# A change to a kernel

A Trainium2 kernel in raw Bass. Each change is traced through the code before it is run; then its result is given, and at the end why.

## The inputs

From the reference program:

~~~python
kernel_name = 'mk_vit_tower_d1_tok_img1024_r4_26cbeb'
~~~

The reference program's inputs, by name, type and shape:

~~~text
x: float32 [32, 3, 112, 112]
L0_tok_W: float32 [256, 768]
L0_tok_b: float32 [256]
L0_attn_w_attn: float32 [256, 768]
L0_attn_w_proj: float32 [256, 256]
L0_attn_lambda_q1: float32 [8]
L0_attn_lambda_q2: float32 [8]
L0_attn_lambda_k1: float32 [8]
L0_attn_lambda_k2: float32 [8]
L0_attn_gamma: float32 [16]
L0_ffn_Wg: float32 [16, 256]
L0_ffn_We_gate: float32 [16, 128, 256]
L0_ffn_We_up: float32 [16, 128, 256]
L0_ffn_We_down: float32 [16, 256, 128]
L0_ffn_Ws_gate: float32 [512, 256]
L0_ffn_Ws_up: float32 [512, 256]
L0_ffn_Ws_down: float32 [256, 512]
L0_ffn_Wsg: float32 [1, 256]
~~~

## The kernel

This version passes the check below. Parts that the changes do not touch are left out, as marked.

~~~python
from contextlib import ExitStack
import concourse.bass as bass
from concourse import mybir
F32 = mybir.dt.float32
F32R = mybir.dt.float32r
BF16 = mybir.dt.bfloat16
I32 = mybir.dt.int32
U32 = mybir.dt.uint32
ALU = mybir.AluOpType
ACT = mybir.ActivationFunctionType
AX = mybir.AxisListType
IMAGES, S, D, PIX = 32, 49, 256, 768
TOK = IMAGES * S
TT = 2 * S
NT = TOK // TT
WTP = 3
KP = PIX // 128
KD = D // 128
HP = 8
VW = 34
SLOT = 64
PARTS = 6
QPART = (0, 0, 1, 1, 0, 2)
KPART = (0, 1, 0, 1, 2, 0)
CHUNK = 4 * S
NCHUNK = TOK // CHUNK
E, TOPK, HID, SH_HID = 16, 2, 128, 512
BLK = 128
NBLK = (TOK * TOPK + E * (BLK - 1)) // BLK
YR = 8
SH = 8 * S
NSH = TOK // SH
SH1 = 2
SB = SH_HID // 128
EGU = E * KD * 2 * HID
WE = EGU + E * D
SGU = SB * KD * 2 * HID
WSH = SGU + SB * D
STG = 1024
EPS = 1e-5
LAMBDA_INIT = 0.8 - 0.6
BIG = -1e30
C_ID = 0
C_UP = C_ID + 128
C_ONE = C_UP + 128
C_SEL = C_ONE + 128
C_MASK = C_SEL + 128
C_RESET = C_MASK + S
C_IOTA = C_RESET + E * NT
C_BLK = C_IOTA + E
C_END = C_BLK + NBLK
# ... lines 52 to 64 left out
def build(nc, xt, wt, tb, wa, wp, gam, lam, wg, we, wsh, cst, out):
    ctx = ExitStack()
    with ctx:
        V, A, T, G, SP = nc.vector, nc.scalar, nc.tensor, nc.gpsimd, nc.sync
        def sem(name):
            return ctx.enter_context(nc.semaphore(name))
        def bc(ap, shape):
            return ap.broadcast_to(shape)
        slots_x = nc.dram_tensor("slots_x", (NBLK * BLK, D), F32, kind="Internal").ap()
        slots_y = nc.dram_tensor("slots_y", (NBLK * BLK, D), F32, kind="Internal").ap()
        h2_dram = nc.dram_tensor("h2_dram", (TOK, D), F32, kind="Internal").ap()
        acc_dram = nc.dram_tensor("acc_dram", (TOK, D), F32, kind="Internal").ap()
        def keep(name, shape, dt=F32):
            return ctx.enter_context(nc.sbuf_tensor(name, shape, dt))
        cs = keep("cs", [128, C_END])
        ident = cs[:, C_ID:C_ID + 128]
        hn2 = keep("hn2", [TT, NT, D])
        hn2T_h = keep("hn2T_h", [128, KD, TOK], F32R)
        hn2T_l = keep("hn2T_l", [128, KD, TOK], F32R)
        logits = keep("logits", [TT, NT, E + 1])
# ... lines 85 to 92 left out
        def ea(name, shape, dt=F32):
            return early.enter_context(nc.sbuf_tensor(name, shape, dt))
# ... lines 95 to 98 left out
        wp_h = ea("wp_h", [128, 2, D], F32R)
        wp_l = ea("wp_l", [128, 2, D], F32R)
        wg_sb = ea("wg_sb", [128, KD, E + 1])
# ... lines 102 to 119 left out
        def fa(name, shape, dt=F32):
            return first.enter_context(nc.sbuf_tensor(name, shape, dt))
# ... lines 122 to 138 left out
        parts = ea("parts", [128, 4, 3, CHUNK], BF16)
        rest = [ea(f"rest{n}", [128, CHUNK]) for n in range(2)]
# ... lines 141 to 144 left out
        PT = [ea(f"PT{n}", [TT, 4, 128]) for n in range(2)]
        rz = ea("rz", [128, 8])
        on = ea("on", [128, 8, 16])
# ... lines 148 to 157 left out
        ao = ea("ao", [128, 2, HP, 16])
        aT_h = ea("aT_h", [128, 2, 2, S], F32R)
        aT_l = ea("aT_l", [128, 2, 2, S], F32R)
        h2 = [ea(f"h2{n}", [TT, D]) for n in range(2)]
        hn2w = [ea(f"hn2w{n}", [TT, D]) for n in range(2)]
        st2 = ea("st2", [TT, 6])
        mv2 = ea("mv2", [TT, 2])
        ve2 = ea("ve2", [TT, 1])
        ln2 = ea("ln2", [TT, 1])
        q0 = ea("q0", [TT, 1])
        q1 = ea("q1", [TT, 1])
        q2 = ea("q2", [TT, 1])
        q3 = ea("q3", [TT, 1])
        rs2 = ea("rs2", [TT, 1])
        h2T = ea("h2T", [128, KD, TT])
        early.close()
        def la(name, shape, dt=F32):
            return ctx.enter_context(nc.sbuf_tensor(name, shape, dt))
# ... lines 176 to 186 left out
        def ma(name, shape, dt=F32):
            return middle.enter_context(nc.sbuf_tensor(name, shape, dt))
# ... lines 189 to 224 left out
        bank = [ctx.enter_context(nc.psum_tensor(f"bank{n}", [128, 512], F32)) for n in range(8)]
# ... lines 226 to 243 left out
        qk_made, part0, rest1, part1, part2 = (sem(n) for n in ("qk_made", "part0", "rest1", "part1", "part2"))
# ... lines 245 to 252 left out
        ao_done, ao_turned, aT_hi, aT_lo, projected = (
            sem(n) for n in ("ao_done", "ao_turned", "aT_hi", "aT_lo", "projected"))
        h2_done, st2_done, mv2_done, ve2_done, ln2_done, q0_done = (
            sem(n) for n in ("h2_done", "st2_done", "mv2_done", "ve2_done", "ln2_done", "q0_done"))
        hn2_kept = sem("hn2_kept")
        newton2, hn2_done, hn2_turned, h2T_done, h2T_hi, h2T_lo = (
            sem(n) for n in ("newton2", "hn2_done", "hn2_turned", "h2T_done", "h2T_hi", "h2T_lo"))
        gated, logit_done = sem("gated"), sem("logit_done")
# ... lines 261 to 280 left out
        def need(eng, s, value):
            if isinstance(value, int) and value <= 0:
                return
            eng.wait_ge(s, value)
        NZ = NBLK * BLK // (128 * 5)
        assert NZ == NT // 2
        NW, NS = WE // STG, WSH // STG
        SPLITS = ((0, 1), (2,), (3, 4), (5,))
        assert NW == SH1 * 6
        def pipeline(eng, steps, count, mod, lead, lag, begin=None):
            def turn(b, q):
                if begin and q == 0:
                    begin(b)
                for ahead, step in steps:
                    if isinstance(b, int) and not 0 <= b + ahead < count:
                        continue
                    step(b + ahead, (q + ahead) % mod)
            for b in range(-lead, 4):
                turn(b, b % mod)
            with eng.Fori(4 // mod, count // mod - 1) as t:
                for q in range(mod):
                    turn(mod * t + q, q)
            for b in range(count - mod, count + lag):
                turn(b, b % mod)
        def embedding(eng, steps):
            pipeline(eng, steps, NT, 2, 1, 2)
        def blocks(eng, steps, begin=None):
            pipeline(eng, steps, NBLK, 4, 1, 2, begin)
        POSTS = {0: [("P", -2)], 1: [("N", -2)], 2: [("G", -2), ("R", -1)], 3: [("A", -1)],
                 4: [("P", -1)], 5: [("N", -1)], 6: [("G", -1), ("R", 0)], 7: [("A", 0)]}
        def attention(eng, steps, qk, post):
            def half(c, k, cc, last):
                for item in steps:
                    if item == "rest":
                        if k < 4 and not last:
                            qk(c + 1, k, 1 - cc)
                        for what, ahead in POSTS.get(k, ()):
                            tile = 2 * c + ahead
                            if not (isinstance(tile, int) and tile < 0):
                                post(what, tile, ahead % 2, c, k, last)
                        continue
                    lag, step = item
                    c_, k_, cc_ = (c, k - lag, cc) if k >= lag else (c - 1, k - lag + 8, 1 - cc)
                    if not (isinstance(c_, int) and c_ < 0) and k_ < 8:
                        step(c_, k_, cc_)
            def chunk(c, cc, last=False):
                for k in range(8):
                    half(c, k, cc, last)
            chunk(0, 0)
            chunk(1, 1)
            with eng.Fori(1, NCHUNK // 2 - 1) as s:
                chunk(2 * s, 0)
                chunk(2 * s + 1, 1)
            chunk(NCHUNK - 2, 0)
            chunk(NCHUNK - 1, 1, last=True)
            half(NCHUNK - 1, 8, 1, True)
            half(NCHUNK - 1, 9, 1, True)
            for what, tile in (("P", NT - 2), ("N", NT - 2), ("G", NT - 2), ("R", NT - 1), ("A", NT - 1),
                               ("P", NT - 1), ("N", NT - 1), ("G", NT - 1)):
                post(what, tile, tile % 2, NCHUNK - 1, 8, True)
        block = ctx.enter_context(nc.Block())
        @block.sync
        def _(sp):
            def row(value):
                return value if isinstance(value, int) else sp.snap(value)
            def load_x(i, b):
                r = row(i * 128)
                need(sp, x_lo, i - 1)
                need(sp, x_hi, i - 1)
                sp.dma_start(xr[b][:].rearrange("p k t -> p (k t)"), xt[bass.ds(r, 128), :]).then_inc(x_in[b], 16)
# ... lines 351 to 391 left out
            def chunk(c, cc, last=False):
                if not last:
                    stack(c + 1, 1 - cc)
                for p in range(2):
                    if not (isinstance(c, int) and c == 0):
                        store_h2(2 * c - 2 + p, p)
                    if not last:
                        load_vx(2 * p, c + 1)
                        load_vx(2 * p + 1, c + 1)
            def store_h2(pair, b):
                r = row(pair * TT)
                sp.wait_ge(h2_done, pair + 1)
                sp.dma_start(h2_dram[bass.ds(r, TT), :], h2[b][:]).then_inc(h2_out[b], 16)
# ... lines 405 to 411 left out
            store_h2(NT - 2, 0)
            store_h2(NT - 1, 1)
            sp.wait_ge(logit_done, NT)
            for b in range(2):
                sp.wait_ge(h2_out[b], 16 * NT // 2)
            def stage(n, b, weights, at):
                at = row(at)
                need(sp, w_lo, n - 2)
                sp.dma_start(stg[b][:], weights[:, bass.ds(at, STG)]).then_inc(stg_in[b], 16)
            def load_h2r(t, b):
                r = row(t * TT)
                need(sp, sh_acc, t - 1)
                sp.dma_start(h2r[b][:], h2_dram[bass.ds(r, TT), :]).then_inc(h2_in[b], 16)
            def store_acc(t, b):
                r = row(t * TT)
                sp.wait_ge(sh_acc, t + 1)
                sp.dma_start(acc_dram[bass.ds(r, TT), :], acc[b][:]).then_inc(acc_out[b], 16)
            def shared_tiles(c, last):
                for tt in range(4):
                    if not (last and tt >= 2):
                        load_h2r(4 * c + tt + 2, tt % 2)
                    store_acc(4 * c + tt, tt % 2)
# ... lines 434 to 443 left out
            def load_block(b, q):
                r = row(b * BLK)
                need(sp, b_turned, b - 3)
                sp.dma_start(bx[q][:], slots_x[bass.ds(r, BLK), :]).then_inc(bx_in[q], 16)
            def store_block(b, q):
                r = row(b * BLK)
                sp.wait_ge(b_ykept, b + 1)
                sp.dma_start(slots_y[bass.ds(r, BLK), :], by[q][:]).then_inc(by_out[q], 16)
# ... lines 452 to 464 left out
            def load_acc(t, par):
                sp.wait_ge(acc_out[par], 16 * (t // 2 + 1))
                need(sp, part_sum, t - 1)
                sp.dma_start(accr[par][:], acc_dram[t * TT:(t + 1) * TT, :]).then_inc(acc_in[par], 16)
            def store_out(t, par):
                sp.wait_ge(fin_done, t + 1)
                sp.dma_start(out[t * TT:(t + 1) * TT, :], fin[par][:]).then_inc(fin_out[par], 16)
# ... lines 472 to 485 left out
        def _(pool):
            def split_lo(i, b):
                pool.wait_ge(x_hi, i + 1)
                need(pool, embedded, i - 1)
                G.tensor_tensor(x_l[b][:], xr[b][:], x_h[b][:].bitcast(F32), ALU.subtract).then_inc(x_lo, 1)
            split_lo(0, 0)
            split_lo(1, 1)
            with pool.Fori(1, NT // 2) as t:
                split_lo(2 * t, 0)
                split_lo(2 * t + 1, 1)
            G.memset(zero[:], 0.0).then_inc(pool_init, 1)
            G.memset(three[:], 3.0).then_inc(pool_init, 1)
            G.memset(woff[:], 0).then_inc(pool_init, 1)
            G.memset(vst[:, :, :, 32:VW], 1.0).then_inc(pool_init, 1)
            for n in range(4):
                G.memset(vx[n][:], 0.0).then_inc(pool_init, 1)
            zx = slots_x.rearrange("(n p r) d -> n p (r d)", p=128, r=5)
            def norm_tile(tile, b):
                pool.wait_ge(att_done, 4 * tile + 4)
                need(pool, ms_done, tile)
                a = att[b][:].rearrange("p i h d -> p (i h) d")
                G.tensor_tensor(sq[:], a, a, ALU.mult).then_inc(sq_done, 1)
                pool.wait_ge(r0_done, tile + 1)
                G.tensor_tensor(nt1[:], r0[:], r0[:], ALU.mult).then_inc(newton, 1)
                pool.wait_ge(newton, 4 * tile + 1)
                G.tensor_tensor(nt2[:], nt1[:], ms2[:], ALU.mult).then_inc(newton, 1)
                pool.wait_ge(newton, 4 * tile + 2)
                G.tensor_tensor(nt3[:], three[:], nt2[:], ALU.subtract).then_inc(newton, 1)
                pool.wait_ge(newton, 4 * tile + 3)
                G.tensor_tensor(rr[:], r0[:], nt3[:], ALU.mult).then_inc(newton, 1)
                pool.wait_ge(newton, 4 * tile + 4)
                need(pool, ao_turned, tile)
                G.tensor_tensor(ao[:].rearrange("p i h d -> p (i h) d"), a,
                                bc(rr[:].unsqueeze(2), [128, 2 * HP, 16]), ALU.mult).then_inc(ao_done, 1)
            pool.wait_ge(pool_init, 8)
            with pool.Fori(0, NZ) as t:
                G.dma_start(zx[bass.ds(t, 1)].rearrange("a p n -> (a p) n"), zero[:]).then_inc(zeroed, 16)
                norm_tile(2 * t, 0)
                norm_tile(2 * t + 1, 1)
            pool.wait_ge(slots_known, 1)
            pool.wait_ge(zeroed, 16 * NZ)
            for k in range(TOPK):
                for i in range(NT):
                    G.indirect_dma_start(out=slots_x, out_offset=bass.IndirectOffsetOnAxis(ap=slot_u[:, k, i:i + 1], axis=0),
                                         in_=hn2[:, i, :], in_offset=None).then_inc(scattered, 16)
            for q in range(4):
                pool.wait_ge(by_out[q], 16 * NBLK // 4)
            for i in range(NT):
                if i >= YR:
                    pool.wait_ge(fin_done, i - YR + 1)
                for k in range(TOPK):
                    G.indirect_dma_start(out=hn2[:, TOPK * (i % YR) + k, :], out_offset=None, in_=slots_y,
                                         in_offset=bass.IndirectOffsetOnAxis(ap=slot_u[:, k, i:i + 1], axis=0)).then_inc(y_in[i % YR], 16)
        @block.scalar
        def _(act):
# ... lines 541 to 554 left out
            def split_wa(i, b):
                if isinstance(i, int) and i == 2:
                    act.wait_ge(wa_in, 16)
                    A.activation(wa_h[:], war[:], ACT.Copy).then_inc(wa_hi, 1)
            def guess(i, b):
# ... lines 560 to 562 left out
                need(act, h_newton, 3 * i - 3)
                A.activation(y1[b][:], ln1[b][:], ACT.Exp, scale=-0.5).then_inc(h_guess, 1)
            def keep_hT(i, b):
                act.wait_ge(hn_turned, i + 1)
                A.activation(hT_h[:, :, bass.ds(i * TT, TT)],
                             bank[4 + b][:, 0:KD * TT].rearrange("p (k t) -> p k t", k=KD), ACT.Copy).then_inc(hT_hi, 1)
            embedding(act, [(1, split_x), (0, guess), (-2, keep_hT), (0, split_wa)])
            act.wait_ge(lam_b, 1)
            A.activation(laml[:], lam2[:], ACT.Exp).then_inc(lam_c, 1)
            act.wait_ge(wp_g, 1)
            A.activation(wp_h[:], wpg[:], ACT.Copy).then_inc(wp_hi, 1)
            def qk(c, m, cc):
                act.wait_ge(qk_made, 4 * c + m + 1)
                need(act, stacked[1 - cc], 192 * (c + cc))
                A.activation(parts[:, m, 0, :], bank[6 + m % 2][:, 0:CHUNK], ACT.Copy,
                             scale=0.125 if m < 2 else 1.0).then_inc(part0, 1)
                act.wait_ge(rest1, 4 * c + m + 1)
                A.activation(parts[:, m, 1, :], rest[m % 2][:], ACT.Copy).then_inc(part1, 1)
            for m in range(4):
                qk(0, m, 0)
            act.wait_ge(pool_init, 8)
            for i in range(NT):
                act.wait_ge(v_made, i + 1)
                A.activation(vst[:, i, :, 0:32], bank[4 + i % 2][0:TT, 0:D].rearrange("p (h n) -> p h n", h=HP),
                             ACT.Copy).then_inc(v_kept, 1)
            def exp_half(c, k, cc):
                u, b = 8 * c + k, k % 2
                act.wait_ge(turned, u + 1)
                need(act, weighed, u - 1)
                A.activation(PT[b][:].rearrange("p a t -> p (a t)"), bank[2 + b][0:TT, :], ACT.Exp).then_inc(exped, 1)
            def post(what, tile, b, c, k, last):
                if what == "R":
                    act.wait_ge(ms2_done, tile + 1)
                    A.activation(lnr[:], ms2[:], ACT.Ln).then_inc(ln_done, 1)
                    act.wait_ge(ln_done, tile + 1)
                    need(act, newton, 4 * tile)
                    A.activation(r0[:], lnr[:], ACT.Exp, scale=-0.5).then_inc(r0_done, 1)
                elif what == "A":
                    act.wait_ge(ao_turned, tile + 1)
                    need(act, projected, tile)
                    A.activation(aT_h[:], bank[6][:, 0:256].rearrange("p (i j t) -> p j i t", i=2, j=2)[:, :, :, 0:S],
                                 ACT.Copy).then_inc(aT_hi, 1)
                elif what == "P":
                    act.wait_ge(ve2_done, tile + 1)
                    A.activation(ln2[:], ve2[:], ACT.Ln).then_inc(ln2_done, 1)
                    act.wait_ge(ln2_done, tile + 1)
                    need(act, newton2, 4 * tile)
                    A.activation(q0[:], ln2[:], ACT.Exp, scale=-0.5).then_inc(q0_done, 1)
                elif what == "N":
                    act.wait_ge(hn2_done, tile + 1)
                    A.activation(hn2[:, bass.ds(tile, 1), :].rearrange("p a n -> p (a n)"), hn2w[b][:], ACT.Copy).then_inc(hn2_kept, 1)
                    act.wait_ge(hn2_turned, tile + 1)
                    need(act, h2T_lo, tile)
                    need(act, gated, tile)
                    A.activation(h2T[:].rearrange("p k t -> p (k t)"), bank[6][:, 0:KD * TT], ACT.Copy).then_inc(h2T_done, 1)
            attention(act, [(1, exp_half), "rest"], qk=qk, post=post)
            act.wait_ge(gate_diff, 1)
            A.activation(ed[:], dl[:], ACT.Exp).then_inc(e_exp, 1)
            A.activation(ez[:], logits[:, :, E], ACT.Exp, scale=-1.0).then_inc(e_exp, 1)
            def split_hi(n, b, dst):
                act.wait_ge(stg_in[b], 16 * ((n - b) // 3 + 1) if isinstance(n, int) else 16 * (n + 1))
                A.activation(dst, stg[b][:], ACT.Copy).then_inc(w_hi, 1)
            for n in range(NS):
                split_hi(n, n, wsh_h[:, n * STG:(n + 1) * STG])
# ... lines 627 to 640 left out
            def block_hi(b, q):
                par = q % 2
                act.wait_ge(b_turned, b + 1)
                need(act, b_gu, b - 1)
                A.activation(bxT_h[par][:].rearrange("p k t -> p (k t)"), bank[par][:, 0:D], ACT.Copy).then_inc(b_hi, 1)
            def block_silu(b, q):
                par = q % 2
                act.wait_ge(b_gu, b + 1)
                need(act, b_h, b - 1)
                A.activation(bsg[par][:], bank[2 + par][:, 0:HID], ACT.Silu).then_inc(b_silu, 1)
            def block_hhi(b, q):
                par = q % 2
                act.wait_ge(b_hturned, b + 1)
                need(act, b_y, b - 1)
                A.activation(bhT_h[par][:], bank[4 + par][:, 0:BLK], ACT.Copy).then_inc(b_hhi, 1)
            def block_keep(b, q):
                act.wait_ge(b_y, b + 1)
                need(act, by_out[q], 4 * b - 4 * q)
                A.activation(by[q][:], bank[6 + q % 2][:, 0:D], ACT.Copy).then_inc(b_ykept, 1)
# ... lines 660 to 663 left out
        def _(dve):
# ... lines 665 to 670 left out
            def h_of(i):
                return h[:, bass.ds(i, 1), :].rearrange("p a n -> p (a n)")
            def embed_out(i, b):
                dve.wait_ge(embedded, i + 1)
                V.tensor_tensor(h_of(i), bank[6 + b][0:TT, 0:D], bias[:], ALU.add).then_inc(h_done, 1)
            def stats(i, b):
                dve.wait_ge(small_in, 64)
                dve.wait_ge(h_done, i + 1)
                V.bn_stats(st1[b][:], h_of(i)).then_inc(h_stats, 1)
            def aggregate(i, b):
                dve.wait_ge(small_in, 64)
                dve.wait_ge(h_stats, i + 1)
                V.bn_aggr(mv1[b][:], st1[b][:]).then_inc(h_aggr, 1)
            def variance(i, b):
                dve.wait_ge(h_aggr, i + 1)
                V.tensor_scalar(ve1[b][:], mv1[b][:, 1:2], EPS, None, ALU.add).then_inc(h_var, 1)
            def newton_a(i, b):
                dve.wait_ge(h_guess, i + 1)
                V.scalar_tensor_tensor(yx1[b][:], y1[b][:], ve1[b][:], y1[b][:], ALU.mult, ALU.mult).then_inc(h_newton, 1)
            def newton_b(i, b):
                dve.wait_ge(h_newton, 3 * i + 1)
                V.tensor_scalar(yn1[b][:], yx1[b][:], -0.5, 1.5, ALU.mult, ALU.add).then_inc(h_newton, 1)
            def newton_c(i, b):
                dve.wait_ge(h_newton, 3 * i + 2)
                V.tensor_tensor(rs1[b][:], y1[b][:], yn1[b][:], ALU.mult).then_inc(h_newton, 1)
            def norm(i, b):
                dve.wait_ge(h_newton, 3 * i + 3)
                need(dve, hn_turned, i - 1)
                V.tensor_scalar(hn[b][:], h_of(i), mv1[b][:, 0:1], rs1[b][:], ALU.subtract, ALU.mult).then_inc(hn_done, 1)
            def keep_lo(i, b):
                dve.wait_ge(hT_hi, i + 1)
                V.tensor_tensor(hT_l[:, :, bass.ds(i * TT, TT)],
                                bank[4 + b][:, 0:KD * TT].rearrange("p (k t) -> p k t", k=KD),
                                hT_h[:, :, bass.ds(i * TT, TT)].bitcast(F32), ALU.subtract).then_inc(hT_lo, 1)
            def split_wa(i, b):
                if isinstance(i, int) and i == 2:
                    dve.wait_ge(wa_hi, 1)
                    V.tensor_tensor(wa_l[:], war[:], wa_h[:].bitcast(F32), ALU.subtract).then_inc(wa_lo, 1)
            embedding(dve, [(-1, newton_a), (0, embed_out), (-1, newton_b), (0, stats), (-1, newton_c), (0, aggregate),
                            (-1, norm), (0, variance), (-2, keep_lo), (0, split_wa)])
            V.tensor_tensor(lamt[:], lam_sb[:, 0:2, :], lam_sb[:, 2:4, :], ALU.mult).then_inc(lam_a, 1)
            dve.wait_ge(lam_a, 1)
            V.tensor_reduce(lam2[:], lamt[:], AX.X, ALU.add).then_inc(lam_b, 1)
            dve.wait_ge(lam_c, 1)
            V.tensor_tensor(lamd[:], laml[:, 1:2], laml[:, 0:1], ALU.subtract).then_inc(lam_d, 1)
# ... lines 716 to 723 left out
            V.tensor_copy(up_bf[:], cs[:, C_UP:C_UP + 128]).then_inc(init_done, 1)
            dve.wait_ge(wp_hi, 1)
            V.tensor_tensor(wp_l[:], wpg[:], wp_h[:].bitcast(F32), ALU.subtract).then_inc(wp_lo, 1)
            def qk(c, m, cc):
                scale = 0.125 if m < 2 else 1.0
                dve.wait_ge(part0, 4 * c + m + 1)
                V.scalar_tensor_tensor(rest[m % 2][:], bank[6 + m % 2][:, 0:CHUNK], scale, parts[:, m, 0, :],
                                       ALU.mult, ALU.subtract).then_inc(rest1, 1)
                dve.wait_ge(part1, 4 * c + m + 1)
                V.tensor_tensor(parts[:, m, 2, :], rest[m % 2][:], parts[:, m, 1, :], ALU.subtract).then_inc(part2, 1)
            for m in range(4):
                qk(0, m, 0)
            dve.wait_ge(lam_e, 1)
            def halves(c, k):
                return 8 * c + k, k % 2, bank[k % 2][:, 0:8 * S].rearrange("p (m s) -> p m s", m=8)
            def row_max(c, k, cc):
                u, b, s3 = halves(c, k)
                dve.wait_ge(scored, u + 1)
                V.tensor_reduce(smax[b][:], s3, AX.X, ALU.max).then_inc(maxed, 1)
# ... lines 743 to 748 left out
            def products(b):
                return bank[4 + b][:, 0:4 * 2 * VW].rearrange("p (m n) -> p m n", n=VW)
            def row_sums(c, k, cc):
                u, b = 8 * c + k, k % 2
                dve.wait_ge(weighed, u + 1)
                V.reciprocal(rz[:], products(b)[:, :, 32]).then_inc(rz_done, 1)
# ... lines 755 to 761 left out
            def difference(c, k, cc):
# ... lines 763 to 765 left out
                need(dve, ao_done, tile - 1)
                V.scalar_tensor_tensor(att[tb_][:, img, 4 * b:4 * b + 4, :], o4[:, :, 1, :], neglam[:, 0:1], o4[:, :, 0, :],
                                       ALU.mult, ALU.add).then_inc(att_done, 1)
            def newton_step(s, tile, x, y0, a1, a2, a3, y):
                V.tensor_tensor(a1, y0, y0, ALU.mult).then_inc(s, 1)
                dve.wait_ge(s, 4 * tile + 1)
                V.tensor_tensor(a2, a1, x, ALU.mult).then_inc(s, 1)
                dve.wait_ge(s, 4 * tile + 2)
                V.tensor_scalar(a3, a2, -0.5, 1.5, ALU.mult, ALU.add).then_inc(s, 1)
                dve.wait_ge(s, 4 * tile + 3)
                V.tensor_tensor(y, y0, a3, ALU.mult).then_inc(s, 1)
            def post(what, tile, b, c, k, last):
                if what == "R":
                    dve.wait_ge(sq_done, tile + 1)
                    V.tensor_reduce(ms[:], sq[:], AX.X, ALU.add).then_inc(ms_done, 1)
                    dve.wait_ge(ms_done, tile + 1)
                    V.tensor_scalar(ms2[:], ms[:], 1.0 / 16.0, EPS, ALU.mult, ALU.add).then_inc(ms2_done, 1)
                elif what == "A":
                    dve.wait_ge(aT_hi, tile + 1)
                    V.tensor_tensor(aT_l[:], bank[6][:, 0:256].rearrange("p (i j t) -> p j i t", i=2, j=2)[:, :, :, 0:S],
                                    aT_h[:].bitcast(F32), ALU.subtract).then_inc(aT_lo, 1)
                elif what == "P":
                    dve.wait_ge(projected, tile + 1)
                    need(dve, h2_out[b], 8 * tile - 8 * b)
                    V.tensor_tensor(h2[b][:], bank[7][0:TT, 0:D], h[:, bass.ds(tile, 1), :].rearrange("p a n -> p (a n)"),
                                    ALU.add).then_inc(h2_done, 1)
                    dve.wait_ge(h2_done, tile + 1)
                    V.bn_stats(st2[:], h2[b][:]).then_inc(st2_done, 1)
                    dve.wait_ge(small_in, 64)
                    dve.wait_ge(st2_done, tile + 1)
                    V.bn_aggr(mv2[:], st2[:]).then_inc(mv2_done, 1)
                    dve.wait_ge(mv2_done, tile + 1)
                    V.tensor_scalar(ve2[:], mv2[:, 1:2], EPS, None, ALU.add).then_inc(ve2_done, 1)
                    dve.wait_ge(q0_done, tile + 1)
                    newton_step(newton2, tile, ve2[:], q0[:], q1[:], q2[:], q3[:], rs2[:])
                    dve.wait_ge(newton2, 4 * tile + 4)
                    need(dve, hn2_turned, tile - 1)
                    need(dve, hn2_kept, tile - 1)
                    V.tensor_scalar(hn2w[b][:], h2[b][:], mv2[:, 0:1], rs2[:],
                                    ALU.subtract, ALU.mult).then_inc(hn2_done, 1)
                elif what == "N":
                    dve.wait_ge(h2T_done, tile + 1)
                    tok = bass.ds(tile * TT, TT)
                    V.tensor_copy(hn2T_h[:, :, tok], h2T[:]).then_inc(h2T_hi, 1)
                    dve.wait_ge(h2T_hi, tile + 1)
                    V.tensor_tensor(hn2T_l[:, :, tok], h2T[:], hn2T_h[:, :, tok].bitcast(F32), ALU.subtract).then_inc(h2T_lo, 1)
                elif what == "G":
                    dve.wait_ge(gated, tile + 1)
                    V.tensor_copy(logits[:, bass.ds(tile, 1), :].rearrange("p a n -> p (a n)"),
                                  bank[7][0:TT, 0:E + 1]).then_inc(logit_done, 1)
            attention(dve, [(0, row_max), (2, row_sums), (0, centre), (2, normalise), "rest", (2, difference)], qk=qk, post=post)
            dve.wait_ge(h2_out[0], 16 * NT // 2)
            dve.wait_ge(h2_out[1], 16 * NT // 2)
            dve.wait_ge(logit_done, NT)
            dve.wait_ge(zeroed, 16 * NZ)
            done = [0]
            def link(ins):
                done[0] += 1
                ins.then_inc(routing, 1)
                dve.wait_ge(routing, done[0])
# ... lines 826 to 898 left out
            def block_lo(b, q):
                par = q % 2
                dve.wait_ge(b_hi, b + 1)
                V.tensor_tensor(bxT_l[par][:].rearrange("p k t -> p (k t)"), bank[par][:, 0:D],
                                bxT_h[par][:].rearrange("p k t -> p (k t)").bitcast(F32), ALU.subtract).then_inc(b_lo, 1)
            def block_h(b, q):
                par = q % 2
                dve.wait_ge(b_silu, b + 1)
                need(dve, b_hturned, b - 1)
                V.tensor_tensor(bh[par][:], bsg[par][:], bank[2 + par][:, HID:2 * HID], ALU.mult).then_inc(b_h, 1)
            def block_hlo(b, q):
                par = q % 2
                dve.wait_ge(b_hhi, b + 1)
                V.tensor_tensor(bhT_l[par][:], bank[4 + par][:, 0:BLK], bhT_h[par][:].bitcast(F32), ALU.subtract).then_inc(b_hlo, 1)
# ... lines 913 to 929 left out
        def _(pe):
            def product(out, pairs):
                n = 3 * len(pairs)
                for m, (lh, ll, rh, rl) in enumerate(pairs):
                    for q, (a, b) in enumerate(((lh, rh), (lh, rl), (ll, rh))):
                        last = T.matmul(out, a, b, start=(3 * m + q == 0), stop=(3 * m + q == n - 1))
                return last
# ... lines 937 to 955 left out
            pe.wait_ge(hT_lo, NT)
            def qk(c, m, cc):
                need(pe, rest1, 4 * c + m - 1)
                need(pe, (aT_lo, h2_done, h2T_done, logit_done)[m], 2 * c - 3)
                tok = bass.ds(c * CHUNK, CHUNK)
                w = slice(m * 128, (m + 1) * 128)
                product(bank[6 + m % 2][:, 0:CHUNK], [(wa_h[:, k, w], wa_l[:, k, w], hT_h[:, k, tok], hT_l[:, k, tok])
                                                      for k in range(KD)]).then_inc(qk_made, 1)
# ... lines 964 to 986 left out
            def turn(c, k, cc):
                u, b = 8 * c + k, k % 2
                pe.wait_ge(centred, u + 1)
                need(pe, exped, u - 1)
                for m in range(4):
                    last = T.transpose(bank[2 + b][0:TT, m * 128:(m + 1) * 128], Sm[b][:, m, :], ident)
                last.then_inc(turned, 1)
# ... lines 994 to 1000 left out
                    last = T.matmul(bank[4 + b][:, m * 2 * VW:(m + 1) * 2 * VW].rearrange("p (j n) -> p j n", j=2), PT[b][:, m, :],
                                    vx[n][:, :, h0:h0 + VW], start=True, stop=True)
                last.then_inc(weighed, 1)
            def post(what, tile, b, c, k, last):
                made6 = 4 * c + 4 + (1, 1, 3, 3, 3, 3, 3, 3)[k] if not last else 4 * NCHUNK
                made7 = 4 * c + 4 + (0, 2, 2, 4, 4, 4, 4, 4)[k] if not last else 4 * NCHUNK
                if what == "A":
                    pe.wait_ge(ao_done, tile + 1)
                    pe.wait_ge(rest1, made6)
                    need(pe, h2T_done, tile)
                    for i in range(2):
                        end = T.transpose(bank[6][:, i * 128:(i + 1) * 128], ao[:, i, :, :].rearrange("p h d -> p (h d)"), ident)
                    end.then_inc(ao_turned, 1)
                elif what == "P":
                    pe.wait_ge(aT_lo, tile + 1)
                    pe.wait_ge(rest1, made7)
                    need(pe, logit_done, tile)
                    product(bank[7][0:TT, 0:D], [(aT_h[:, j].rearrange("p i t -> p (i t)"), aT_l[:, j].rearrange("p i t -> p (i t)"), wp_h[:, j, :], wp_l[:, j, :])
                                                 for j in range(2)]).then_inc(projected, 1)
                elif what == "N":
                    pe.wait_ge(hn2_done, tile + 1)
                    pe.wait_ge(rest1, made6)
                    pe.wait_ge(aT_lo, tile + 1)
                    for k_ in range(KD):
                        end = T.transpose(bank[6][:, k_ * TT:(k_ + 1) * TT], hn2w[b][:, k_ * 128:(k_ + 1) * 128], ident[0:TT, 0:TT])
                    end.then_inc(hn2_turned, 1)
                elif what == "G":
                    pe.wait_ge(h2T_done, tile + 1)
                    pe.wait_ge(rest1, made7)
                    pe.wait_ge(h2_done, tile + 1)
                    for k_ in range(KD):
                        end = T.matmul(bank[7][0:TT, 0:E + 1], h2T[:, k_, :], wg_sb[:, k_, :], start=(k_ == 0), stop=(k_ == KD - 1))
                    end.then_inc(gated, 1)
            attention(pe, [(0, scores), (1, turn), (2, weigh), "rest"], qk=qk, post=post)
            pe.wait_ge(chosen, 1)
            rhs = both[:].rearrange("p e i -> p (e i)")
            T.matmul(bank[0][0:TT, 0:E * NT], up_bf[0:TT, 0:TT], rhs, start=True, stop=True)
            T.matmul(bank[1][0:TT, 0:E * NT], one_bf[0:TT, 0:TT], rhs, start=True, stop=True).then_inc(counted, 1)
            pe.wait_ge(slots_known, 1)
            pe.wait_ge(w_lo, NS)
# ... lines 1041 to 1102 left out
def kernel(**inputs):
# ... lines 1104 to 1108 left out
    P_, G_ = 16, 7
# ... lines 1110 to 1115 left out
    def gate_up(w):
        return w.reshape(w.shape[0], 2 * HID, KD, 128).transpose(3, 0, 2, 1).reshape(128, -1)
    arrays = {
# ... lines 1119 to 1123 left out
        "gam": np.tile(a["L0_attn_gamma"], HP).reshape(128, 1),
# ... lines 1125 to 1132 left out
    aps = [nc.dram_tensor(k, v.shape, mb.dt.from_np(v.dtype), kind="ExternalInput").ap() for k, v in arrays.items()]
    aps.append(nc.dram_tensor("out", (TOK, D), F32, kind="ExternalOutput").ap())
# ... lines 1135 to 1138 left out
~~~

## The check

Each version is built for the chip and then run in the instruction-level simulator with its race detector on. The run must end, and the outputs must be finite and agree with the reference within bounds. A version can fail by a data race, a semaphore race, a deadlock, NaN or inf, wrong values, a read of memory that it has not written, or a refusal by the build. The simulator fills memory that was never written with NaN and refuses most reads of bytes that still belong to an earlier tile.

## Change 1, to the kernel above

~~~diff
--- before.py
+++ after.py
@@ -303,41 +303,38 @@
             for b in range(count - mod, count + lag):
                 turn(b, b % mod)
         def embedding(eng, steps):
-            pipeline(eng, steps, NT, 2, 1, 2)
+            pipeline(eng, steps, NT, 2, 1, 3)
         def blocks(eng, steps, begin=None):
             pipeline(eng, steps, NBLK, 4, 1, 2, begin)
-        POSTS = {0: [("P", -2)], 1: [("N", -2)], 2: [("G", -2), ("R", -1)], 3: [("A", -1)],
-                 4: [("P", -1)], 5: [("N", -1)], 6: [("G", -1), ("R", 0)], 7: [("A", 0)]}
-        def attention(eng, steps, qk, post):
+        POSTS = (("N", -3),), (("A", -2),), (("P", -2),), (("n", -2), ("G", -3), ("R", -1)), \
+            (("N", -2),), (("A", -1),), (("P", -1),), (("n", -1), ("G", -2), ("R", 0))
+        def attention(eng, *steps):
             def half(c, k, cc, last):
-                for item in steps:
-                    if item == "rest":
-                        if k < 4 and not last:
-                            qk(c + 1, k, 1 - cc)
-                        for what, ahead in POSTS.get(k, ()):
+                for kind, *lag, step in steps:
+                    if kind == "half":
+                        back = k < lag[0]
+                        c_, k_, cc_ = (c - 1, k - lag[0] + 8, 1 - cc) if back else (c, k - lag[0], cc)
+                        if not isinstance(c_, int) or 0 <= c_ < NCHUNK:
+                            step(c_, k_, cc_)
+                    elif kind == "qk":
+                        m = k - lag[0]
+                        if 0 <= m < 4 and not last:
+                            step(c + 1, m, 1 - cc)
+                    else:
+                        for what, ahead in POSTS[k]:
                             tile = 2 * c + ahead
-                            if not (isinstance(tile, int) and tile < 0):
-                                post(what, tile, ahead % 2, c, k, last)
-                        continue
-                    lag, step = item
-                    c_, k_, cc_ = (c, k - lag, cc) if k >= lag else (c - 1, k - lag + 8, 1 - cc)
-                    if not (isinstance(c_, int) and c_ < 0) and k_ < 8:
-                        step(c_, k_, cc_)
-            def chunk(c, cc, last=False):
+                            if not isinstance(tile, int) or 0 <= tile < NT:
+                                step(what, tile, ahead % 2, c, k)
+            def chunk(c, cc):
                 for k in range(8):
-                    half(c, k, cc, last)
+                    half(c, k, cc, isinstance(c, int) and c >= NCHUNK - 1)
             chunk(0, 0)
             chunk(1, 1)
             with eng.Fori(1, NCHUNK // 2 - 1) as s:
                 chunk(2 * s, 0)
                 chunk(2 * s + 1, 1)
-            chunk(NCHUNK - 2, 0)
-            chunk(NCHUNK - 1, 1, last=True)
-            half(NCHUNK - 1, 8, 1, True)
-            half(NCHUNK - 1, 9, 1, True)
-            for what, tile in (("P", NT - 2), ("N", NT - 2), ("G", NT - 2), ("R", NT - 1), ("A", NT - 1),
-                               ("P", NT - 1), ("N", NT - 1), ("G", NT - 1)):
-                post(what, tile, tile % 2, NCHUNK - 1, 8, True)
+            for c in range(NCHUNK - 2, NCHUNK + 2):
+                chunk(c, c % 2)
         block = ctx.enter_context(nc.Block())
         @block.sync
         def _(sp):
@@ -566,20 +563,22 @@
                 act.wait_ge(hn_turned, i + 1)
                 A.activation(hT_h[:, :, bass.ds(i * TT, TT)],
                              bank[4 + b][:, 0:KD * TT].rearrange("p (k t) -> p k t", k=KD), ACT.Copy).then_inc(hT_hi, 1)
-            embedding(act, [(1, split_x), (0, guess), (-2, keep_hT), (0, split_wa)])
+            embedding(act, [(1, split_x), (-1, guess), (-3, keep_hT), (0, split_wa)])
             act.wait_ge(lam_b, 1)
             A.activation(laml[:], lam2[:], ACT.Exp).then_inc(lam_c, 1)
             act.wait_ge(wp_g, 1)
             A.activation(wp_h[:], wpg[:], ACT.Copy).then_inc(wp_hi, 1)
-            def qk(c, m, cc):
+            def part_0(c, m, cc):
                 act.wait_ge(qk_made, 4 * c + m + 1)
                 need(act, stacked[1 - cc], 192 * (c + cc))
                 A.activation(parts[:, m, 0, :], bank[6 + m % 2][:, 0:CHUNK], ACT.Copy,
                              scale=0.125 if m < 2 else 1.0).then_inc(part0, 1)
+            def part_1(c, m, cc):
                 act.wait_ge(rest1, 4 * c + m + 1)
                 A.activation(parts[:, m, 1, :], rest[m % 2][:], ACT.Copy).then_inc(part1, 1)
             for m in range(4):
-                qk(0, m, 0)
+                part_0(0, m, 0)
+                part_1(0, m, 0)
             act.wait_ge(pool_init, 8)
             for i in range(NT):
                 act.wait_ge(v_made, i + 1)
@@ -590,7 +589,7 @@
                 act.wait_ge(turned, u + 1)
                 need(act, weighed, u - 1)
                 A.activation(PT[b][:].rearrange("p a t -> p (a t)"), bank[2 + b][0:TT, :], ACT.Exp).then_inc(exped, 1)
-            def post(what, tile, b, c, k, last):
+            def post(what, tile, b, c, k):
                 if what == "R":
                     act.wait_ge(ms2_done, tile + 1)
                     A.activation(lnr[:], ms2[:], ACT.Ln).then_inc(ln_done, 1)
@@ -600,22 +599,27 @@
                 elif what == "A":
                     act.wait_ge(ao_turned, tile + 1)
                     need(act, projected, tile)
-                    A.activation(aT_h[:], bank[6][:, 0:256].rearrange("p (i j t) -> p j i t", i=2, j=2)[:, :, :, 0:S],
+                    A.activation(aT_h[:], bank[6 + b][:, 0:256].rearrange("p (i j t) -> p j i t", i=2, j=2)[:, :, :, 0:S],
                                  ACT.Copy).then_inc(aT_hi, 1)
                 elif what == "P":
                     act.wait_ge(ve2_done, tile + 1)
                     A.activation(ln2[:], ve2[:], ACT.Ln).then_inc(ln2_done, 1)
                     act.wait_ge(ln2_done, tile + 1)
-                    need(act, newton2, 4 * tile)
+                    need(act, newton2, 3 * tile)
                     A.activation(q0[:], ln2[:], ACT.Exp, scale=-0.5).then_inc(q0_done, 1)
                 elif what == "N":
-                    act.wait_ge(hn2_done, tile + 1)
-                    A.activation(hn2[:, bass.ds(tile, 1), :].rearrange("p a n -> p (a n)"), hn2w[b][:], ACT.Copy).then_inc(hn2_kept, 1)
                     act.wait_ge(hn2_turned, tile + 1)
                     need(act, h2T_lo, tile)
                     need(act, gated, tile)
-                    A.activation(h2T[:].rearrange("p k t -> p (k t)"), bank[6][:, 0:KD * TT], ACT.Copy).then_inc(h2T_done, 1)
-            attention(act, [(1, exp_half), "rest"], qk=qk, post=post)
+                    A.activation(h2T[:].rearrange("p k t -> p (k t)"), bank[6 + b][:, 0:KD * TT], ACT.Copy).then_inc(h2T_done, 1)
+                    A.activation(hn2[:, bass.ds(tile, 1), :].rearrange("p a n -> p (a n)"), hn2w[b][:], ACT.Copy).then_inc(hn2_kept, 1)
+                    act.wait_ge(h2T_done, tile + 1)
+                    A.activation(hn2T_h[:, :, bass.ds(tile * TT, TT)], h2T[:], ACT.Copy).then_inc(h2T_hi, 1)
+                elif what == "G":
+                    act.wait_ge(gated, tile + 1)
+                    A.activation(logits[:, bass.ds(tile, 1), :].rearrange("p a n -> p (a n)"),
+                                 bank[7 - b][0:TT, 0:E + 1], ACT.Copy).then_inc(logit_done, 1)
+            attention(act, ("qk", 0, part_0), ("half", 1, exp_half), ("qk", 0, part_1), ("post", post))
             act.wait_ge(gate_diff, 1)
             A.activation(ed[:], dl[:], ACT.Exp).then_inc(e_exp, 1)
             A.activation(ez[:], logits[:, :, E], ACT.Exp, scale=-1.0).then_inc(e_exp, 1)
@@ -707,7 +711,7 @@
                     dve.wait_ge(wa_hi, 1)
                     V.tensor_tensor(wa_l[:], war[:], wa_h[:].bitcast(F32), ALU.subtract).then_inc(wa_lo, 1)
             embedding(dve, [(-1, newton_a), (0, embed_out), (-1, newton_b), (0, stats), (-1, newton_c), (0, aggregate),
-                            (-1, norm), (0, variance), (-2, keep_lo), (0, split_wa)])
+                            (-1, norm), (0, variance), (-3, keep_lo), (0, split_wa)])
             V.tensor_tensor(lamt[:], lam_sb[:, 0:2, :], lam_sb[:, 2:4, :], ALU.mult).then_inc(lam_a, 1)
             dve.wait_ge(lam_a, 1)
             V.tensor_reduce(lam2[:], lamt[:], AX.X, ALU.add).then_inc(lam_b, 1)
@@ -724,15 +728,16 @@
             V.tensor_copy(up_bf[:], cs[:, C_UP:C_UP + 128]).then_inc(init_done, 1)
             dve.wait_ge(wp_hi, 1)
             V.tensor_tensor(wp_l[:], wpg[:], wp_h[:].bitcast(F32), ALU.subtract).then_inc(wp_lo, 1)
-            def qk(c, m, cc):
-                scale = 0.125 if m < 2 else 1.0
+            def qk_rest(c, m, cc):
                 dve.wait_ge(part0, 4 * c + m + 1)
-                V.scalar_tensor_tensor(rest[m % 2][:], bank[6 + m % 2][:, 0:CHUNK], scale, parts[:, m, 0, :],
+                V.scalar_tensor_tensor(rest[m % 2][:], bank[6 + m % 2][:, 0:CHUNK], 0.125 if m < 2 else 1.0, parts[:, m, 0, :],
                                        ALU.mult, ALU.subtract).then_inc(rest1, 1)
+            def part_2(c, m, cc):
                 dve.wait_ge(part1, 4 * c + m + 1)
                 V.tensor_tensor(parts[:, m, 2, :], rest[m % 2][:], parts[:, m, 1, :], ALU.subtract).then_inc(part2, 1)
             for m in range(4):
-                qk(0, m, 0)
+                qk_rest(0, m, 0)
+                part_2(0, m, 0)
             dve.wait_ge(lam_e, 1)
             def halves(c, k):
                 return 8 * c + k, k % 2, bank[k % 2][:, 0:8 * S].rearrange("p (m s) -> p m s", m=8)
@@ -766,15 +771,7 @@
                 need(dve, ao_done, tile - 1)
                 V.scalar_tensor_tensor(att[tb_][:, img, 4 * b:4 * b + 4, :], o4[:, :, 1, :], neglam[:, 0:1], o4[:, :, 0, :],
                                        ALU.mult, ALU.add).then_inc(att_done, 1)
-            def newton_step(s, tile, x, y0, a1, a2, a3, y):
-                V.tensor_tensor(a1, y0, y0, ALU.mult).then_inc(s, 1)
-                dve.wait_ge(s, 4 * tile + 1)
-                V.tensor_tensor(a2, a1, x, ALU.mult).then_inc(s, 1)
-                dve.wait_ge(s, 4 * tile + 2)
-                V.tensor_scalar(a3, a2, -0.5, 1.5, ALU.mult, ALU.add).then_inc(s, 1)
-                dve.wait_ge(s, 4 * tile + 3)
-                V.tensor_tensor(y, y0, a3, ALU.mult).then_inc(s, 1)
-            def post(what, tile, b, c, k, last):
+            def post(what, tile, b, c, k):
                 if what == "R":
                     dve.wait_ge(sq_done, tile + 1)
                     V.tensor_reduce(ms[:], sq[:], AX.X, ALU.add).then_inc(ms_done, 1)
@@ -782,13 +779,12 @@
                     V.tensor_scalar(ms2[:], ms[:], 1.0 / 16.0, EPS, ALU.mult, ALU.add).then_inc(ms2_done, 1)
                 elif what == "A":
                     dve.wait_ge(aT_hi, tile + 1)
-                    V.tensor_tensor(aT_l[:], bank[6][:, 0:256].rearrange("p (i j t) -> p j i t", i=2, j=2)[:, :, :, 0:S],
+                    V.tensor_tensor(aT_l[:], bank[6 + b][:, 0:256].rearrange("p (i j t) -> p j i t", i=2, j=2)[:, :, :, 0:S],
                                     aT_h[:].bitcast(F32), ALU.subtract).then_inc(aT_lo, 1)
                 elif what == "P":
                     dve.wait_ge(projected, tile + 1)
                     need(dve, h2_out[b], 8 * tile - 8 * b)
-                    V.tensor_tensor(h2[b][:], bank[7][0:TT, 0:D], h[:, bass.ds(tile, 1), :].rearrange("p a n -> p (a n)"),
-                                    ALU.add).then_inc(h2_done, 1)
+                    V.tensor_tensor(h2[b][:], bank[7 - b][0:TT, 0:D], h_of(tile), ALU.add).then_inc(h2_done, 1)
                     dve.wait_ge(h2_done, tile + 1)
                     V.bn_stats(st2[:], h2[b][:]).then_inc(st2_done, 1)
                     dve.wait_ge(small_in, 64)
@@ -796,24 +792,24 @@
                     V.bn_aggr(mv2[:], st2[:]).then_inc(mv2_done, 1)
                     dve.wait_ge(mv2_done, tile + 1)
                     V.tensor_scalar(ve2[:], mv2[:, 1:2], EPS, None, ALU.add).then_inc(ve2_done, 1)
+                elif what == "n":
                     dve.wait_ge(q0_done, tile + 1)
-                    newton_step(newton2, tile, ve2[:], q0[:], q1[:], q2[:], q3[:], rs2[:])
-                    dve.wait_ge(newton2, 4 * tile + 4)
+                    V.scalar_tensor_tensor(q1[:], q0[:], ve2[:], q0[:], ALU.mult, ALU.mult).then_inc(newton2, 1)
+                    dve.wait_ge(newton2, 3 * tile + 1)
+                    V.tensor_scalar(q2[:], q1[:], -0.5, 1.5, ALU.mult, ALU.add).then_inc(newton2, 1)
+                    dve.wait_ge(newton2, 3 * tile + 2)
+                    V.tensor_tensor(rs2[:], q0[:], q2[:], ALU.mult).then_inc(newton2, 1)
+                    dve.wait_ge(newton2, 3 * tile + 3)
                     need(dve, hn2_turned, tile - 1)
                     need(dve, hn2_kept, tile - 1)
                     V.tensor_scalar(hn2w[b][:], h2[b][:], mv2[:, 0:1], rs2[:],
                                     ALU.subtract, ALU.mult).then_inc(hn2_done, 1)
                 elif what == "N":
-                    dve.wait_ge(h2T_done, tile + 1)
+                    dve.wait_ge(h2T_hi, tile + 1)
                     tok = bass.ds(tile * TT, TT)
-                    V.tensor_copy(hn2T_h[:, :, tok], h2T[:]).then_inc(h2T_hi, 1)
-                    dve.wait_ge(h2T_hi, tile + 1)
                     V.tensor_tensor(hn2T_l[:, :, tok], h2T[:], hn2T_h[:, :, tok].bitcast(F32), ALU.subtract).then_inc(h2T_lo, 1)
-                elif what == "G":
-                    dve.wait_ge(gated, tile + 1)
-                    V.tensor_copy(logits[:, bass.ds(tile, 1), :].rearrange("p a n -> p (a n)"),
-                                  bank[7][0:TT, 0:E + 1]).then_inc(logit_done, 1)
-            attention(dve, [(0, row_max), (2, row_sums), (0, centre), (2, normalise), "rest", (2, difference)], qk=qk, post=post)
+            attention(dve, ("half", 0, row_max), ("half", 3, row_sums), ("half", 0, centre), ("half", 3, normalise),
+                      ("qk", 1, part_2), ("qk", 0, qk_rest), ("post", post), ("half", 3, difference))
             dve.wait_ge(h2_out[0], 16 * NT // 2)
             dve.wait_ge(h2_out[1], 16 * NT // 2)
             dve.wait_ge(logit_done, NT)
@@ -956,7 +952,7 @@
             pe.wait_ge(hT_lo, NT)
             def qk(c, m, cc):
                 need(pe, rest1, 4 * c + m - 1)
-                need(pe, (aT_lo, h2_done, h2T_done, logit_done)[m], 2 * c - 3)
+                need(pe, (h2_done, h2T_done, aT_lo, h2_done)[m], 2 * c + (-4, -4, -3, -3)[m])
                 tok = bass.ds(c * CHUNK, CHUNK)
                 w = slice(m * 128, (m + 1) * 128)
                 product(bank[6 + m % 2][:, 0:CHUNK], [(wa_h[:, k, w], wa_l[:, k, w], hT_h[:, k, tok], hT_l[:, k, tok])
@@ -1001,37 +997,38 @@
                     last = T.matmul(bank[4 + b][:, m * 2 * VW:(m + 1) * 2 * VW].rearrange("p (j n) -> p j n", j=2), PT[b][:, m, :],
                                     vx[n][:, :, h0:h0 + VW], start=True, stop=True)
                 last.then_inc(weighed, 1)
-            def post(what, tile, b, c, k, last):
-                made6 = 4 * c + 4 + (1, 1, 3, 3, 3, 3, 3, 3)[k] if not last else 4 * NCHUNK
-                made7 = 4 * c + 4 + (0, 2, 2, 4, 4, 4, 4, 4)[k] if not last else 4 * NCHUNK
+            def post(what, tile, b, c, k):
+                made = 4 * (c + 1) + min(k, 4) if not isinstance(c, int) else min(4 * (c + 1) + min(k, 4), 4 * NCHUNK)
                 if what == "A":
                     pe.wait_ge(ao_done, tile + 1)
-                    pe.wait_ge(rest1, made6)
-                    need(pe, h2T_done, tile)
+                    pe.wait_ge(rest1, made)
                     for i in range(2):
-                        end = T.transpose(bank[6][:, i * 128:(i + 1) * 128], ao[:, i, :, :].rearrange("p h d -> p (h d)"), ident)
+                        end = T.transpose(bank[6 + b][:, i * 128:(i + 1) * 128], ao[:, i, :, :].rearrange("p h d -> p (h d)"), ident)
                     end.then_inc(ao_turned, 1)
                 elif what == "P":
                     pe.wait_ge(aT_lo, tile + 1)
-                    pe.wait_ge(rest1, made7)
-                    need(pe, logit_done, tile)
-                    product(bank[7][0:TT, 0:D], [(aT_h[:, j].rearrange("p i t -> p (i t)"), aT_l[:, j].rearrange("p i t -> p (i t)"), wp_h[:, j, :], wp_l[:, j, :])
-                                                 for j in range(2)]).then_inc(projected, 1)
+                    if b == 0:
+                        pe.wait_ge(rest1, made)
+                    else:
+                        need(pe, h2T_done, tile)
+                    product(bank[7 - b][0:TT, 0:D], [(aT_h[:, j].rearrange("p i t -> p (i t)"), aT_l[:, j].rearrange("p i t -> p (i t)"), wp_h[:, j, :], wp_l[:, j, :])
+                                                     for j in range(2)]).then_inc(projected, 1)
                 elif what == "N":
                     pe.wait_ge(hn2_done, tile + 1)
-                    pe.wait_ge(rest1, made6)
-                    pe.wait_ge(aT_lo, tile + 1)
+                    need(pe, logit_done, tile)
                     for k_ in range(KD):
-                        end = T.transpose(bank[6][:, k_ * TT:(k_ + 1) * TT], hn2w[b][:, k_ * 128:(k_ + 1) * 128], ident[0:TT, 0:TT])
+                        end = T.transpose(bank[6 + b][:, k_ * TT:(k_ + 1) * TT], hn2w[b][:, k_ * 128:(k_ + 1) * 128], ident[0:TT, 0:TT])
                     end.then_inc(hn2_turned, 1)
                 elif what == "G":
                     pe.wait_ge(h2T_done, tile + 1)
-                    pe.wait_ge(rest1, made7)
-                    pe.wait_ge(h2_done, tile + 1)
+                    if b == 0:
+                        pe.wait_ge(aT_lo, min(tile + 2, NT) if isinstance(tile, int) else tile + 2)
+                    else:
+                        pe.wait_ge(rest1, made)
                     for k_ in range(KD):
-                        end = T.matmul(bank[7][0:TT, 0:E + 1], h2T[:, k_, :], wg_sb[:, k_, :], start=(k_ == 0), stop=(k_ == KD - 1))
+                        end = T.matmul(bank[7 - b][0:TT, 0:E + 1], h2T[:, k_, :], wg_sb[:, k_, :], start=(k_ == 0), stop=(k_ == KD - 1))
                     end.then_inc(gated, 1)
-            attention(pe, [(0, scores), (1, turn), (2, weigh), "rest"], qk=qk, post=post)
+            attention(pe, ("qk", 0, qk), ("post", post), ("half", 0, scores), ("half", 1, turn), ("half", 2, weigh))
             pe.wait_ge(chosen, 1)
             rhs = both[:].rearrange("p e i -> p (e i)")
             T.matmul(bank[0][0:TT, 0:E * NT], up_bf[0:TT, 0:TT], rhs, start=True, stop=True)
~~~

### Trace

1. The diff, hunk by hunk.
- `embedding` lag goes from 2 to 3. `POSTS` gets a new order with a new item "n", and `attention` takes tagged steps and runs chunks 0 to 9.
- ACT: `guess` at -1, `keep_hT` at -3; `part_0`/`part_1` split; posts use `bank[6 + b]`; ACT now writes `hn2T_h` (h2T_hi) and `logits` (logit_done).
- DVE: `keep_lo` at -3; `qk_rest`/`part_2` split, with `part_2` one half late; the Newton step becomes three ops in "n"; row_sums, normalise and difference lag 3; P reads `bank[7 - b]`.
- PE: new waits in `qk` and in posts A, P, N, G; qk and post come first in each half.

2. Embedding pipeline, NT=16, mod 2. The prefix runs b=-1..3, the Fori b=4..13, the tail b=14..18. In the Fori, b-3 is at least 1 and b+1 at most 14. At b=18, `keep_hT(15)` and `keep_lo(15)` run, so `pe.wait_ge(hT_lo, NT)` is reached. DVE turn b does `newton_a(b-1)`; ACT turn b does `guess(b-1)`, whose variance was made in DVE turn b-1. `norm(b-1)` needs hn_turned b-2, a turn_hn of tile b-3, whose bank predecessor b-5 was kept in turn b-2. No cycle shows. The body of turn_hn is not printed.

3. Which tiles run where? Even tile 2c-2: A at k=1, P 2, n 3, N 4, G 7. Odd tile 2c-1: A 5, P 6, n 7, then N at 0 and G at 3 of chunk c+1. R(2c-1) is at 3, R(2c) at 7. The parity `ahead % 2` matches the tile. The Fori covers c=2..5, static chunks 6..9. Chunk 8 holds tiles 14 and 15, and chunk 9 holds N(15), G(15). Every tile 0..15 gets each post once.

4. Do PE writes into bank 6 wait for the last reader? PE order in chunk c: qk0(c+1), A(2c-2), qk2, G(2c-3), N(2c-2), P(2c-1).
- qk0 follows P(2c-3): h2_done >= 2(c+1)-4 = 2c-2, right.
- A: rest1 >= 4(c+1)+1, right. qk2: aT_lo >= 2c-1, right.
- G(2c-3): rest1 >= 4c+7, the count after m=2. N: logit_done >= 2c-2. P: h2T_done >= 2c-1. All match.

5. Bank 7: N(2c-3), qk1, P(2c-2), qk3, A(2c-1), G(2c-2).
- N: logit_done >= 2c-3 covers G(2c-4). qk1: h2T_done >= 2c-2. P: rest1 >= 4c+6. qk3: h2_done >= 2c-1. A: rest1 >= 4c+8. G: aT_lo >= 2c. All match.

6. First trip: G(-1) is skipped at (1,3), so N(0) at (1,4) follows qk2 of chunk 2 in bank 6 with no rest1 wait, and `need(pe, logit_done, 0)` emits nothing. Is the read by `qk_rest(2,2)` over? rest1 must be 11. ACT's `part_1(2,2)` at (1,2) waits for 11 before ACT's P(0) raises q0_done; DVE's "n" waits for q0_done, then raises hn2_done, and N(0) waits for that. The chain of waits orders it.

7. Last trips, where qk is absent. A(12) in bank 6 follows P(11) and needs h2_done 12. PE's N(11) at (7,0) waited hn2_done 12, which lies behind it. P(12) in bank 7 follows N(11): aT_lo 13 comes from aT_hi 13, raised by ACT after its own `act.wait_ge(h2T_done, tile + 1)`. G(11) in bank 6 follows A(12), and PE's P(12) waited aT_lo 13. A(13) follows P(12), and N(12) waited hn2_done 13. Chunk 8 repeats this. G(14) waits aT_lo min(16,16). G(15) follows P(15), behind h2T_done 16.

8. Deadlock by halves. PE qk2 at (c,2) needs DVE's A(2c-2) at (c,1); that needs ACT's A at (c,1), behind exp_half(c,0), whose turn(c,0) is in PE (c,1). A(2c-2) needs ao_done from R(2c-2) at (c-1,7); att_done 8c-4 comes with difference(c-1,3) in DVE (c-1,6). R(2c-1) at (c,3) needs att_done 8c, raised at DVE (c,2). difference(c,4) at (c,7) needs ao_done 2c, from R at (c,3). PE N(2c-2) at (c,4) needs ACT's G at (c,3) and DVE's n at (c,3). PE P(2c-1) at (c,6) needs aT_lo from (c,5). N(2c-1) at (c+1,0) needs n at (c,7). Every wait points backwards. SP waits h2_done 2c-1 and 2c, from DVE (c,2) and (c,6), before loading vx for c+1, which weigh first uses at PE (c+1,2). That is early enough.

9. Split parts. `rest[m % 2]` is rewritten by `qk_rest(m+2)` at k=m+2, after `part_2(m)` at k=m+1, which waited part1; ACT's read is finished too. `parts[:, m, 2]` for m=3 comes at k=4 of the same chunk, and last stays false until c=7. The body of stack is not printed; its printed counter users still match 4c+m+1.

10. Single buffers. q0 waits `newton2, 3 * tile`, and "n" makes exactly three increments. ve2 and mv2 are next rewritten by P of the next tile, after "n". hn2w[b] waits hn2_turned and hn2_kept at tile-1. h2T is rewritten after h2T_lo and gated reach tile; G(2c-3) sits at PE (c,3) ahead of ACT's N(2c-2) at (c,4). aT_h waits projected = tile. h2T_hi and logit_done are each raised by one engine only.

11. Operand legality. ACT copies read PSUM or SBUF and write SBUF, including F32R, as `hT_h` does. `scalar_tensor_tensor` with `ve2[:]` has the shape newton_a uses, and q0*ve2*q0 then -0.5, 1.5 is the same Newton formula.

12. Removed ordering: logit_done used to come from DVE after DVE's own read of h2T. Now ACT's G(15) raises it after PE's G(15), and neither waits h2T_lo 16. SP waits `logit_done, NT` and h2_out, then may load `stg`. DVE's subtract of N(15) reads `h2T`, an early buffer closed before the later allocations. Could `stg` lie on `h2T`? `h2T` is 2*98*4 = 784 bytes at the very end of the early region; the allocation of `stg` is left out, so overlap cannot be shown. Other early buffers are drained: hn2w by hn2_turned and ACT order, h2 by h2_out and hn2_done, aT by projected. The next ACT and PE users wait for gate_diff or chosen, which DVE raises later. This remains a possible but unproved race.

13. Does the scatter of hn2 still follow ACT's write? hn2_kept(15) precedes G(15) in ACT's queue; the Trainium skill calls ScalarE strict FIFO, and DVE waits logit_done 16 before routing.

14. Weighing. No certain fault appears. The riskiest new access whose order can be checked is N(0) into bank 6, closed by `act.wait_ge(rest1, 4 * c + m + 1)` ahead of q0_done. The residual risk is the `stg` load against DVE's last h2T read, dependent on unseen addresses. The forecast is a pass, with a data race as the alternative.

Verdict before the run: it passes the check (chance of passing: 82 in 100).

### Result

The version failed with a data race.

~~~text
RaceCondition: Single-core race (core 0)
WRITE(stg0) without proper synchronization with prior op READ(h2T) which is DVE instruction #798, but this WRITE is only synchronized with DVE instructions through #797. The current op is SDMA packets on HWDGE queue of SP (qSPDynamicHW) engines 0,1,2,3,4,5,6,7,8,9,10,11,12,13,14,15 (#298 on engine 0).
Prior Instruction I-3932 : DVE TensorTensor wait:S[h2T_hi]>=16 out=[dt.float32r@hn2T_l_set+1470:[[3136, 128], [1568, 2], [1, 98]]] in=[dt.float32@h2T_set:[[196, 128], [1, 196]], dt.float32@hn2T_h_set+1470:[[3136, 128], [1568, 2], [1, 98]]] op=AluOpType.subtract  update:S[h2T_lo]++1
Current Instruction I-552 :  SP DMACopy wait:S[h2_out1]>=128 out=[dt.float32@stg0_set:[[1024, 128], [1, 1024]]] in=[dt.float32@wsh_set:[[3072, 128], [1, 1024]]] queue=qSPDynamicHW mode=Copy oob_is_err=True cce_op=AluOpType.bypass single_packet=False ant_dge_precooked=True  update:S[stg_in0]+=16
~~~

## Trying a fix

Step 12 found it: DVE instruction #798 is the `h2T` subtract of N(15), and the `stg0` write is ordered only through #797. ACT's `logit_done` no longer covers that read. SP needs `h2T_lo` at NT, the increment on that instruction, once before all staging loads.

~~~diff
--- before.py
+++ after.py
@@ -410,4 +410,5 @@
             store_h2(NT - 1, 1)
             sp.wait_ge(logit_done, NT)
+            sp.wait_ge(h2T_lo, NT)
             for b in range(2):
                 sp.wait_ge(h2_out[b], 16 * NT // 2)
~~~

The last DVE read of `h2T` raises `h2T_lo` to 16, so SP's first `stg` load now follows it. The count is exact: N runs once for each of 16 tiles. DVE's N(15) needs only `h2T_hi` 16, which no staging load feeds, so no cycle arises. ACT's own reads of `h2T` precede its last `logit_done`. The remaining risk is a later fault in left-out lines that this stop hid. Chance of passing: 90 in 100.

The patched version passed the check.

The pass confirms that the missing order was between DVE's last `h2T` read and SP's staging loads; the patched version was not run on a chip. The patch cures the fault. It gives up only the overlap of SP's later loads with that subtract, and keeps the whole change. ACT could instead wait for `h2T_lo` before its last `logit_done`, which would hold ACT's queue as well.

## Why change 1 failed

The first write to reused bytes must follow the last access to their old contents by every engine. The rule comes from the message and the code.

Before the change DVE subtracted in its "N" and raised `logit_done` later, in its own "G", so `sp.wait_ge(logit_done, NT)` also covered that read.

A chip has the same unordered pair. The Trainium skill's architecture page calls unsynchronised concurrent access a real hazard. A late subtract could read weights in place of `h2T` and store wrong values in `hn2T_l`; how often is not run, and DMA latency may hide it.

The trace in hindsight. Step 12 reached the exact pair, noting that "neither waits h2T_lo 16", and then left it unproved because "overlap cannot be shown". Step 14 therefore forecast a pass and kept the race only as the alternative.

The `stg` allocation is unprinted, but the printed SP code gives strong evidence. `sp.wait_ge(logit_done, NT)` stands before the `stg` and `h2r` loads, which consume neither logits nor any result of "G". Its plain use is to drain buffers about to be reused after `early.close()`. Once `logit_done` changed engine, that drain had to be rechecked for every early buffer. The step also put `h2T` "at the very end" of the region; only its allocation order is printed, while its 784 bytes recount correctly.

Steps 4 to 7 recount correctly on the PSUM waits. The trace named no second fault, and the patched version showed none.

To carry over. When a semaphore's increment moves to another engine, list each wait on it and every earlier access of the old engine that the wait covered, including reads of buffers freed and reused afterwards. A wait whose own data the waiter does not use may point to such a reuse.
